# A change to a kernel

A Trainium2 kernel in Tile for eight cores. Each change is traced through the code before it is run; then its result is given, and at the end why.

## The inputs

From the reference program:

~~~python
kernel_name = 'mk_vit_tower_cls_d1_tok_img768_r4_b27b77'
~~~

The reference program's inputs, by name, type and shape, before any split over the cores:

~~~text
x: bfloat16 [64, 3, 224, 224]
cls_tok: bfloat16 [1, 1, 192]
L0_tok_W_proj: bfloat16 [192, 768]
L0_tok_b_proj: bfloat16 [192]
L0_attn_wq: bfloat16 [4, 192, 192]
L0_attn_wk: bfloat16 [4, 192, 192]
L0_attn_wv: bfloat16 [4, 192, 192]
L0_attn_wo: bfloat16 [4, 192, 192]
L0_attn_w_gate: bfloat16 [192, 768]
L0_attn_w_up: bfloat16 [192, 768]
L0_ffn_gate_w: bfloat16 [192, 4]
L0_ffn_gate_b: bfloat16 [4]
L0_ffn_gate_center: bfloat16 [4]
L0_ffn_w1: bfloat16 [4, 192, 768]
L0_ffn_b1: bfloat16 [4, 768]
L0_ffn_w2: bfloat16 [4, 768, 192]
L0_ffn_b2: bfloat16 [4, 192]
~~~

## The kernel

This version passes the check below.

~~~python
import numpy as np
import ml_dtypes
import concourse.bass as bass
from concourse import mybir
BF = mybir.dt.bfloat16
FH = mybir.dt.float16
F32 = mybir.dt.float32
AF = mybir.ActivationFunctionType
AL = mybir.AluOpType
AX = mybir.AxisListType
NB = 7
WID = [96, 96, 96, 96, 70, 38, 6]
WQ = [95, 95, 95, 95, 69, 37, 5]
LIM = 102400.0
OFF = [0, 96, 192, 288, 384, 454, 492]
PW = 498
S = 197
def input_shard_spec():
    return {"x": (("core_a", "core_b", "hbm"), None, None, None)}
def _consts():
    bf = ml_dtypes.bfloat16
    ident = np.eye(128, dtype=bf)
    mask = np.zeros((128, PW), dtype=np.float32)
    irep = np.zeros((128, 128), dtype=np.float32)
    for p in range(128):
        jj = p % 64
        if jj >= 32:
            continue
        irep[p, jj::32] = 1
        mask[p, :] = -30000.0
        for j in range(NB):
            for r in range(WID[j]):
                k, q = 32 * j + jj, 32 * j + r
                if k < S and q < S and 0 <= q - k < 64:
                    mask[p, OFF[j] + r] = 0
    hm = np.zeros((128, 4), dtype=np.float32)
    for p in range(128):
        hm[p, (p // 16) % 4] = 1
    od = np.zeros((128, 3, 64), dtype=np.float32)
    for p in range(128):
        for v in range(3):
            for c in range(64):
                if c % 4 == p // 32 and (c // 4 == v or c >= 12):
                    od[p, v, c] = 1
    ex = np.zeros((128, 6, 64), dtype=np.float32)
    for i in range(6):
        for c in range(64):
            ex[64 * (i % 2) + 4 * (i // 2) + c // 16, i, c] = 1
    p_, c_ = np.arange(128), np.arange(32)
    osum = (p_[:, None] // 16 == c_[None, :] % 8).astype(bf)
    hm8 = (p_[:, None] // 16 == np.arange(8)[None, :]).astype(np.float32)
    qi = 128 * np.arange(2)[None, :, None] + p_[:, None, None]
    dk = qi - np.arange(S)[None, None, :]
    mq = np.where((dk >= 0) & (dk < 64), 0.0, -1e30).astype(np.float32)
    return ident, mask.astype(np.float16), irep.astype(np.float16), hm, od.astype(bf), ex.astype(bf), osum, hm8, mq
def kernel(tc, ins, outs):
    nc = tc.nc
    out = outs[0]
    ident_d, mask_d, irep_d, hm_d, od_d, ex_d, os_d, hm8_d, mq_d = [nc.inline_tensor(a, name=f"cst{i}") for i, a in enumerate(_consts())]
    PSUM = bass.MemoryType.PSUM
    with tc.tile_pool(name="per", bufs=1) as per:
        identb = per.tile([128, 128], BF, name="identb")
        ident = per.tile([128, 128], FH, name="ident")
        identf = per.tile([128, 128], F32, name="identf")
        nc.sync.dma_start(out=identb[:], in_=ident_d[:, :])
        nc.vector.tensor_copy(ident[:], identb[:])
        nc.vector.tensor_copy(identf[:], identb[:])
        h = per.tile([128, 8, 2, 192], BF, name="h")
        h2 = per.tile([128, 8, 2, 192], F32, name="h2")
        x2T = per.tile([96, 2, 8, S], FH, name="x2T")
        nhalf = per.tile([128, 2], F32, name="nhalf")
        nc.vector.memset(nhalf[:], -0.5)
        epst = per.tile([128, 1], F32, name="epst")
        nc.vector.memset(epst[:], 1e-5)
        NT = [128, S - 128]
        def layernorm(sp, src, n2, dst):
            st = sp.tile([128, 2, 6], F32, name="st", bufs=3)
            mv = sp.tile([128, 2, 2], F32, name="mv", bufs=3)
            ve = sp.tile([128, 2], F32, name="ve", bufs=3)
            rs = sp.tile([128, 2], F32, name="rs", bufs=3)
            for tt in range(2):
                n = NT[tt]
                nc.vector.bn_stats(st[:n, tt], src(tt))
                nc.vector.bn_aggr(mv[:n, tt], st[:n, tt])
                nc.vector.tensor_scalar(ve[:n, tt : tt + 1], mv[:n, tt, 1:2], 1e-5, None, AL.add)
                nc.gpsimd.tensor_tensor(rs[:n, tt : tt + 1], ve[:n, tt : tt + 1], nhalf[:n, tt : tt + 1], AL.pow)
            for tt in range(2):
                n = NT[tt]
                nc.vector.tensor_scalar(dst(tt), src(tt), mv[:n, tt, 0:1], rs[:n, tt : tt + 1], AL.subtract, AL.mult)
        with tc.tile_pool(name="at", bufs=1) as at, \
                tc.tile_pool(name="ps_s", bufs=3, space=PSUM) as ps_s, \
                tc.tile_pool(name="ps_o", bufs=1, space=PSUM) as ps_o, \
                tc.tile_pool(name="ps_w", bufs=3, space=PSUM) as ps_w:
            pool = [None]
            wkc = tc.tile_pool(name="wk", bufs=2)
            wk = pool[0] = wkc.__enter__()
            wp = at.tile([96, 2, 768], BF, name="wp")
            nc.sync.dma_start(out=wp[:], in_=ins["L0_tok_W_proj"][:, :].rearrange("(m p) k -> p m k", p=96))
            X = at.tile([128, 4, 14, 224], BF, name="X")
            x = ins["x"]
            for b4 in range(4):
                for hf in range(2):
                    for c in range(3):
                        eng = [nc.sync, nc.scalar][(hf * 3 + c) % 2]
                        eng.dma_start(out=X[64 * hf + 16 * c : 64 * hf + 16 * c + 16, b4],
                                      in_=x[4 * hf + b4, c].rearrange("(hp ph) w -> ph hp w", ph=16))
            bp = at.tile([96, 2], BF, name="bp")
            nc.gpsimd.dma_start(out=bp[:], in_=ins["L0_tok_b_proj"][:].rearrange("(m p) -> p m", p=96))
            cls = at.tile([96, 2], BF, name="cls")
            nc.gpsimd.dma_start(out=cls[:], in_=ins["cls_tok"][0, 0].rearrange("(m p) -> p m", p=96))
            irep = at.tile([128, 128], FH, name="irep")
            nc.gpsimd.dma_start(out=irep[:], in_=irep_d[:, :])
            mask = at.tile([128, PW], FH, name="mask")
            nc.gpsimd.dma_start(out=mask[:], in_=mask_d[:, :])
            hm = at.tile([128, 4], F32, name="hm")
            nc.gpsimd.dma_start(out=hm[:], in_=hm_d[:, :])
            od = at.tile([128, 3, 64], BF, name="od")
            nc.gpsimd.dma_start(out=od[:], in_=od_d[:, :, :])
            ex = at.tile([128, 6, 64], BF, name="ex")
            nc.gpsimd.dma_start(out=ex[:], in_=ex_d[:, :, :])
            osum = at.tile([128, 32], BF, name="osum")
            nc.gpsimd.dma_start(out=osum[:], in_=os_d[:, :])
            one96 = at.tile([96, 128], BF, name="one96")
            nc.vector.memset(one96[:], 1.0)
            scl = at.tile([128, 8], F32, name="scl")
            raw = {}
            for nm in ("wq", "wk", "wv", "wo"):
                raw[nm] = at.tile([96, 8, 192], BF, name="r" + nm)
                nc.gpsimd.dma_start(out=raw[nm][:], in_=ins["L0_attn_" + nm][:, :, :].rearrange("e (m p) c -> p (e m) c", p=96))
            for nm in ("w_gate", "w_up"):
                raw[nm] = at.tile([96, 2, 768], BF, name="r" + nm)
                nc.gpsimd.dma_start(out=raw[nm][:], in_=ins["L0_attn_" + nm][:, :].rearrange("(m p) k -> p m k", p=96))
            Wt = at.tile([128, 16, 192], BF, name="Wt")
            for m in range(2):
                for q in range(2):
                    pt = ps_w.tile([128, 8, 96], BF, name="pt", tag="w")
                    for pw in range(8):
                        nc.tensor.transpose(pt[0:48, pw, :], wp[:, m, (8 * q + pw) :: 16], identb[0:96, 0:96])
                    nc.vector.tensor_copy(Wt[0:48, 8 * q : 8 * q + 8, 96 * m : 96 * m + 96], pt[0:48])
            nc.sync.dma_start(out=Wt[64:112], in_=Wt[0:48])
            WT = {}
            def prep_qkv():
                for nm in ("wq", "wk", "wv"):
                    WT[nm] = at.tile([96, 2, 768], BF, name="T" + nm)
                    for kk in range(2):
                        pt = ps_w.tile([128, 8, 96], BF, name="pt", tag="w")
                        for em in range(8):
                            nc.tensor.transpose(pt[0:96, em, :], raw[nm][:, em, 96 * kk : 96 * kk + 96], identb[0:96, 0:96])
                        nc.scalar.copy(WT[nm][:, kk, :], pt[0:96].rearrange("p a b -> p (a b)"))
            G = at.tile([128, 6, 384], FH, name="G")
            def prep_g():
                wguT = at.tile([96, 8, 384], BF, name="wguT")
                for gi, nm in enumerate(("w_gate", "w_up")):
                    for m in range(2):
                        pt = ps_w.tile([128, 8, 96], BF, name="pt", tag="w")
                        for ek in range(8):
                            nc.tensor.transpose(pt[0:96, ek, :], raw[nm][:, m, 96 * ek : 96 * ek + 96], identb[0:96, 0:96])
                        nc.vector.tensor_copy(wguT[:, :, gi * 192 + m * 96 : gi * 192 + m * 96 + 96], pt[0:96])
                for i in range(6):
                    pg = ps_w.tile([128, 384], F32, name="pg", tag="w")
                    for hf in range(2):
                        gx = 2 * i + hf
                        e, gg = gx // 3, gx % 3
                        for kk in range(2):
                            nc.tensor.matmul(pg[64 * hf : 64 * hf + 64, :], raw["wo"][:, e * 2 + kk, gg * 64 : gg * 64 + 64],
                                             wguT[:, e * 2 + kk, :], start=kk == 0, stop=kk == 1)
                    nc.vector.tensor_copy(G[:, i, 0:192], pg[:, 0:192])
                    nc.vector.tensor_scalar(G[:, i, 192:384], pg[:, 192:384], 0.5, None, AL.mult)
            prep_qkv()
            xT = at.tile([96, 2, 8, 224], FH, name="xT")
            nc.gpsimd.memset(xT[:, :, :, S:224], 0.0)
            vbds = []
            for z in range(2):
                v_ = at.tile([128, NB, 12, 64], FH, name=f"vbd{z}")
                nc.gpsimd.memset(v_[:], 0.0)
                vbds.append(v_)
            def tok_steps(b4):
                pss = []
                def mm(m):
                    if m == 0:
                        pss.extend(ps_w.tile([96, 2, 196], F32, name="pk", tag="w") for _ in range(2))
                    for pw in range(16):
                        for hf in range(2):
                            nc.tensor.matmul(
                                pss[hf][:, m, :].rearrange("p (a b) -> p a b", b=14),
                                Wt[64 * hf : 64 * hf + 48, pw, 96 * m : 96 * m + 96],
                                X[64 * hf : 64 * hf + 48, b4].rearrange("p hp (wp pw) -> p hp wp pw", pw=16)[:, :, :, pw],
                                start=pw == 0, stop=pw == 15)
                hTs = {}
                def ev(hf):
                    hT = wk.tile([96, 2, S], F32, name="hT", bufs=2)
                    nc.vector.tensor_copy(hT[:, :, 0], cls[:])
                    for m in range(2):
                        nc.scalar.activation(hT[:, m, 1:S], pss[hf][:, m, :], AF.Identity, bias=bp[:, m : m + 1])
                    hTs[hf] = hT
                xhs = {}
                def ln(hf):
                    b = b4 + 4 * hf
                    hT = hTs[hf]
                    pt = ps_w.tile([128, 2, 192], F32, name="pt2", tag="w")
                    for tt in range(2):
                        for m in range(2):
                            nc.tensor.transpose(pt[: NT[tt], tt, 96 * m : 96 * m + 96], hT[:, m, 128 * tt : 128 * tt + NT[tt]], identf[0:96, 0:96])
                    for tt in range(2):
                        nc.scalar.copy(h[: NT[tt], b, tt, :], pt[: NT[tt], tt, :])
                    xh = wk.tile([128, 2, 192], FH, name="xh", bufs=3)
                    layernorm(wk, lambda tt: pt[: NT[tt], tt, :], None, lambda tt: xh[: NT[tt], tt, :])
                    xhs[hf] = xh
                def tr(hf):
                    b = b4 + 4 * hf
                    xh = xhs[hf]
                    px = ps_w.tile([96, 2, S + 1], FH, name="px", tag="w")
                    for m in range(2):
                        for tt in range(2):
                            nc.tensor.transpose(px[:, m, 128 * tt : 128 * tt + NT[tt]], xh[: NT[tt], tt, 96 * m : 96 * m + 96], ident[: NT[tt], : NT[tt]])
                    nc.vector.tensor_copy(xT[:, :, b, 0:S], px[:, :, 0:S])
                return [lambda: mm(0), lambda: mm(1), lambda: (ev(0), ev(1)), lambda: ln(0), lambda: ln(1), lambda: tr(0), lambda: tr(1)]
            st8 = {}
            def prep_steps(b, seq):
                d = st8[b] = {}
                d["vbd"] = vbds[seq % 2]
                L = []
                def qk(nm, i2):
                    if nm not in d:
                        d[nm] = wk.tile([128, 6, 224], FH, name="t" + nm)
                    pq = ps_w.tile([128, 2, 224], F32, name="pq", tag="w")
                    for z in range(2):
                        for kk in range(2):
                            nc.tensor.matmul(pq[:, z, :], WT[nm][:, kk, 128 * (2 * i2 + z) : 128 * (2 * i2 + z) + 128], xT[:, kk, b, :],
                                             start=kk == 0, stop=kk == 1)
                    if nm == "wk":
                        nc.vector.tensor_copy(d[nm][:, 2 * i2 : 2 * i2 + 2, :], pq[:])
                    else:
                        nc.scalar.copy(d[nm][:, 2 * i2 : 2 * i2 + 2, :], pq[:])
                def kb():
                    d["kbd"] = kbd = wk.tile([128, 6 * NB, 4, 32], FH, name="kbd")
                    for hh in range(4):
                        nc.vector.tensor_scalar(kbd[:, :, hh, :], d["wk"][:].rearrange("p i (j k) -> p (i j) k", k=32), hm[:, hh : hh + 1], None, AL.mult)
                def vv(j2):
                    if "vs" not in d:
                        d["vs"] = wk.tile([128, NB, 12, 16], FH, name="vs")
                    nj = min(2, NB - 2 * j2)
                    pv = ps_w.tile([128, 2, 192], F32, name="pv", tag="w")
                    for jz in range(nj):
                        j = 2 * j2 + jz
                        for kk in range(2):
                            for hh in range(4):
                                nc.tensor.matmul(pv[32 * hh : 32 * hh + 32, jz, :].rearrange("p (g d) -> p g d", d=16), xT[:, kk, b, 32 * j : 32 * j + 32],
                                                 WT["wv"][:, kk, :].rearrange("p (g h d) -> p g h d", h=4, d=16)[:, :, hh, :],
                                                 start=kk == 0, stop=kk == 1, tile_position=(0, 32 * hh), skip_group_check=True)
                    nc.scalar.copy(d["vs"][:, 2 * j2 : 2 * j2 + nj].rearrange("p a g d -> p a (g d)"), pv[:, 0:nj, :])
                def vb():
                    for hh in range(4):
                        nc.gpsimd.tensor_copy(d["vbd"][32 * hh : 32 * hh + 32, :, :, 16 * hh : 16 * hh + 16].rearrange("p a g d -> p (a g) d"),
                                              d["vs"][32 * hh : 32 * hh + 32].rearrange("p a g d -> p (a g) d"))
                def sq(nm):
                    d["s" + nm] = sq_ = wk.tile([128, 6, 224], BF, name="sq", bufs=2)
                    nc.vector.tensor_tensor(sq_[:], d[nm][:], d[nm][:], AL.mult)
                def norm(nm):
                    pn = ps_w.tile([96, 2, 224], F32, name="pn", tag="w")
                    for i2 in range(3):
                        nc.tensor.matmul(pn[32 * i2 : 32 * i2 + 32, :, :], osum[:], d["s" + nm][:, 2 * i2 : 2 * i2 + 2, :], start=True, stop=True,
                                         tile_position=(0, 32 * i2), skip_group_check=True)
                    d["m" + nm] = mx_ = wk.tile([96, 2], F32, name="nm_" + nm)
                    nc.vector.tensor_reduce(mx_[:], pn[:], AX.X, AL.max)
                def flag():
                    pf = wk.tile([96, 2], F32, name="pf")
                    nc.vector.tensor_tensor(pf[:], d["mwk"][:], d["mwq"][:], AL.mult)
                    fb = wk.tile([96, 2], BF, name="fb")
                    nc.vector.tensor_scalar(fb[:], pf[:], LIM, None, AL.is_ge)
                    pc = ps_w.tile([128, 2], F32, name="pc", tag="w")
                    nc.tensor.matmul(pc[:], one96[:], fb[:], start=True, stop=True)
                    cn = wk.tile([128, 1], F32, name="cn")
                    nc.vector.tensor_reduce(cn[:], pc[:], AX.X, AL.add)
                    nc.vector.tensor_scalar(scl[:, b : b + 1], cn[:], 0.5, 0.25, AL.is_lt, AL.mult)
                for i2 in range(3):
                    L.append(lambda i2=i2: qk("wk", i2))
                L.append(kb)
                L.append(lambda: sq("wk"))
                for i2 in range(3):
                    L.append(lambda i2=i2: qk("wq", i2))
                L.append(lambda: sq("wq"))
                L.append(lambda: (norm("wk"), norm("wq")))
                L.append(flag)
                for j2 in range(4):
                    L.append(lambda j2=j2: vv(j2))
                L.append(vb)
                return L
            def emit_S(b, i):
                d = st8[b]
                Sp = [ps_s.tile([128, 512], F32, name="Sp") for _ in range(2)]
                for g in range(2):
                    nc.tensor.matmul(Sp[g][:, 0:PW], irep[64 * g : 64 * g + 64, :], mask[64 * g : 64 * g + 64, :], start=True, stop=False, skip_group_check=True)
                for j in range(NB):
                    for g in range(2):
                        nc.tensor.matmul(Sp[g][:, OFF[j] : OFF[j] + WID[j]], d["kbd"][64 * g : 64 * g + 64, i * NB + j, :, :],
                                         d["wq"][64 * g : 64 * g + 64, i, 32 * j : 32 * j + WID[j]], start=False, stop=True, skip_group_check=True)
                P = wk.tile([128, 2, PW], BF, name="P", bufs=6)
                for g in range(2):
                    nc.scalar.activation(P[:, g, :], Sp[g][:, 0:PW], AF.Exp, scale=scl[:, b : b + 1])
                d["P", i] = P
            def emit_PV(b, i):
                d = st8[b]
                if i == 0:
                    d["ou"] = wk.tile([128, 6, S], F32, name="ou")
                if i % 2 == 0:
                    d["ops"] = ps_o.tile([128, 2, S], F32, name="ops")
                ops, P = d["ops"], d["P", i]
                for j in range(NB):
                    for g in range(2):
                        nc.tensor.matmul(ops[64 * g : 64 * g + 64, i % 2, 32 * j : 32 * j + WQ[j]], d["vbd"][:, j, 2 * i + g, :],
                                         P[:, g, OFF[j] : OFF[j] + WQ[j]], start=j == 0, stop=j == NB - 1,
                                         tile_position=(0, 64 * g), skip_group_check=True)
                if i % 2 == 1:
                    nc.scalar.copy(d["ou"][:, i - 1 : i + 1, :], ops[:])
            def emit_D(b, i):
                d = st8[b]
                if i == 1:
                    d["D"] = ps_o.tile([128, 2, S], F32, name="Dps")
                for j in range(NB):
                    for ii in (i - 1, i):
                        hb = 64 * (ii % 2)
                        nc.tensor.matmul(d["D"][hb : hb + 64, :, 32 * j : 32 * j + WQ[j]], od[:, ii // 2, :], d["P", ii][:, :, OFF[j] : OFF[j] + WQ[j]],
                                         start=(ii < 2 and j == 0), stop=(ii >= 4 and j == NB - 1), tile_position=(0, hb), skip_group_check=True)
                if i == 5:
                    rf = wk.tile([128, 2, S], F32, name="rf", bufs=1)
                    nc.vector.reciprocal(rf[:], d["D"][:])
                    d["rb"] = rb = wk.tile([128, 2, S], BF, name="rb")
                    nc.gpsimd.tensor_copy(rb[:], rf[:])
            def tail_steps(b, d, hs, h2s, x2s):
                L = []
                def pr(i2):
                    if i2 == 0:
                        d["oT"] = pool[0].tile([128, 6, S], FH, name="oT")
                    p_ = ps_w.tile([128, 2, S], F32, name="pr", tag="w")
                    for z in range(2):
                        for g in range(2):
                            nc.tensor.matmul(p_[64 * g : 64 * g + 64, z, :], ex[:, 2 * i2 + z, :], d["rb"][:, g, :], start=True, stop=True,
                                             tile_position=(0, 64 * g), skip_group_check=True)
                    nc.vector.tensor_tensor(d["oT"][:, 2 * i2 : 2 * i2 + 2, :], d["ou"][:, 2 * i2 : 2 * i2 + 2, :], p_[:], AL.mult)
                def gu(tt):
                    n = NT[tt]
                    pg = ps_w.tile([128, 384], F32, name="pgu", tag="w")
                    for i in range(6):
                        nc.tensor.matmul(pg[:n, :], d["oT"][:, i, 128 * tt : 128 * tt + n], G[:, i, :], start=i == 0, stop=i == 5)
                    th = pool[0].tile([128, 192], F32, name="th")
                    nc.scalar.activation(th[:n], pg[:n, 0:192], AF.Tanh, scale=0.5)
                    sg = pool[0].tile([128, 192], F32, name="sg")
                    nc.vector.scalar_tensor_tensor(sg[:n], th[:n], 1.0, pg[:n, 0:192], AL.add, AL.mult)
                    nc.vector.tensor_tensor(sg[:n], sg[:n], pg[:n, 192:384], AL.mult)
                    nc.gpsimd.tensor_tensor(h2s(tt), sg[:n], hs(tt), AL.add)
                def ln():
                    d["xh"] = pool[0].tile([128, 2, 192], FH, name="xh", bufs=3)
                    layernorm(pool[0], h2s, None, lambda tt: d["xh"][: NT[tt], tt, :])
                def tr():
                    xh = d["xh"]
                    px = ps_w.tile([96, 2, S + 1], FH, name="px", tag="w")
                    for m in range(2):
                        for tt in range(2):
                            nc.tensor.transpose(px[:, m, 128 * tt : 128 * tt + NT[tt]], xh[: NT[tt], tt, 96 * m : 96 * m + 96], ident[: NT[tt], : NT[tt]])
                    nc.scalar.copy(x2s, px[:, :, 0:S])
                for i2 in range(3):
                    L.append(lambda i2=i2: pr(i2))
                L.append(lambda: gu(0))
                L.append(lambda: gu(1))
                L.append(ln)
                L.append(lambda: None)
                L.append(tr)
                return L
            def tails(b):
                return tail_steps(b, st8[b], lambda tt: h[: NT[tt], b, tt, :], lambda tt: h2[: NT[tt], b, tt, :], x2T[:, :, b, :])
            order = [0, 4, 1, 5, 2, 6, 3, 7]
            plan = {}
            def at_unit(u, f):
                plan.setdefault(u, []).append(f)
            for p_ in range(4):
                t_ = tok_steps(p_)
                for du, k_ in zip((-12, -11, -11, -10, -10, -8, -8), range(7)):
                    at_unit(12 * p_ + du, t_[k_])
            for s in range(8):
                f = prep_steps(order[s], s)
                for du, k_ in zip((-7, -7, -6, -6, -6, -6, -5, -5, -5, -3, -2, -4, -4, -3, -3, -2), range(16)):
                    at_unit(6 * s + du, f[k_])
                f = tails(order[s])
                for du, k_ in zip((10, 10, 10, 11, 12, 12, 12, 15), range(8)):
                    at_unit(6 * s + du, f[k_])
            at_unit(-6, prep_g)
            for u in range(-12, 58):
                if 0 <= u < 48:
                    emit_S(order[u // 6], u % 6)
                if 0 <= u - 1 < 48:
                    emit_PV(order[(u - 1) // 6], (u - 1) % 6)
                if 0 <= u - 2 < 48 and (u - 2) % 2 == 1:
                    emit_D(order[(u - 2) // 6], (u - 2) % 6)
                for f in plan.get(u, ()):
                    f()
            wkc.__exit__(None, None, None)
            with tc.tile_pool(name="fb", bufs=2) as fb:
                pool[0] = fb
                fl = at.tile([128, 2], F32, name="fl")
                nc.vector.tensor_reduce(fl[:, 0:1], scl[:], AX.X, AL.min)
                nc.vector.tensor_scalar(fl[:, 1:2], fl[:, 0:1], 0.1, None, AL.is_lt)
                fli = at.tile([128, 1], mybir.dt.int32, name="fli")
                nc.vector.tensor_copy(fli[:], fl[:, 1:2])
                rv = nc.values_load(fli[0:1, 0:1], min_val=0, max_val=1)
                with tc.If(rv > 0):
                    hm8 = fb.tile([128, 8], F32, name="hm8", bufs=1)
                    nc.sync.dma_start(out=hm8[:], in_=hm8_d[:, :])
                    mq = fb.tile([128, 2, S], F32, name="mq", bufs=1)
                    nc.sync.dma_start(out=mq[:], in_=mq_d[:, :, :])
                    vz = fb.tile([128, 2, 8, 128], FH, name="vz", bufs=1)
                    nc.vector.memset(vz[:], 0.0)
                    with tc.For_i(0, 8, 1) as bi:
                        xb = fb.tile([96, 2, S], FH, name="xb", bufs=1)
                        nc.vector.tensor_copy(xb[:], xT[:, :, bass.ds(bi, 1), 0:S].rearrange("p m o s -> p m (o s)"))
                        hb = fb.tile([128, 2, 192], BF, name="hb", bufs=1)
                        nc.vector.tensor_copy(hb[:], h[:, bass.ds(bi, 1)].rearrange("p o t c -> p (o t) c"))
                        oT = fb.tile([128, 6, S], FH, name="oT")
                        for i in range(6):
                            qs = {}
                            for nm in ("wq", "wk"):
                                pq = ps_w.tile([128, S], F32, name="pq", tag="w")
                                for kk in range(2):
                                    nc.tensor.matmul(pq[:], WT[nm][:, kk, 128 * i : 128 * i + 128], xb[:, kk, :], start=kk == 0, stop=kk == 1)
                                qs[nm] = fb.tile([128, S], FH, name="f" + nm, bufs=1)
                                nc.vector.tensor_copy(qs[nm][:], pq[:])
                            for kt in range(2):
                                pv = ps_w.tile([128, 128], F32, name="pv", tag="w")
                                for kk in range(2):
                                    nc.tensor.matmul(pv[: NT[kt]], xb[:, kk, 128 * kt : 128 * kt + NT[kt]], WT["wv"][:, kk, 128 * i : 128 * i + 128],
                                                     start=kk == 0, stop=kk == 1)
                                for hh in range(8):
                                    nc.vector.tensor_copy(vz[: NT[kt], kt, hh, 16 * hh : 16 * hh + 16], pv[: NT[kt], 16 * hh : 16 * hh + 16])
                            oacc = ps_o.tile([128, 2, S], F32, name="ops")
                            for hh in range(8):
                                km = fb.tile([128, S], FH, name="km", bufs=1)
                                nc.vector.tensor_scalar(km[:], qs["wk"][:], hm8[:, hh : hh + 1], None, AL.mult)
                                for tt in range(2):
                                    n = NT[tt]
                                    ss = ps_s.tile([128, 512], F32, name="Sp")
                                    nc.tensor.matmul(ss[:n, 0:S], qs["wq"][:, 128 * tt : 128 * tt + n], km[:], start=True, stop=True)
                                    sm = fb.tile([128, S], F32, name="sm", bufs=1)
                                    nc.vector.tensor_tensor(sm[:n], ss[:n, 0:S], mq[:n, tt, :], AL.add)
                                    mx4 = fb.tile([128, 4], F32, name="mx4", bufs=1)
                                    nc.vector.tensor_reduce(mx4[:n, 0:1], sm[:n], AX.X, AL.max)
                                    nc.vector.tensor_scalar(sm[:n], sm[:n], mx4[:n, 0:1], -400.0, AL.subtract, AL.max)
                                    nc.scalar.activation(sm[:n], sm[:n], AF.Exp, scale=0.25, accum_out=mx4[:n, 1:2])
                                    nc.vector.reciprocal(mx4[:n, 2:3], mx4[:n, 1:2])
                                    pn = fb.tile([128, S], FH, name="pnrm", bufs=1)
                                    nc.vector.tensor_scalar(pn[:n], sm[:n], mx4[:n, 2:3], None, AL.mult)
                                    for kt in range(2):
                                        nk = NT[kt]
                                        pt_ = ps_w.tile([128, 128], FH, name="ptf", tag="w")
                                        nc.tensor.transpose(pt_[:nk, :n], pn[:n, 128 * kt : 128 * kt + nk], ident[:n, :n])
                                        ptS = fb.tile([128, 128], FH, name="ptS", bufs=1)
                                        nc.vector.tensor_copy(ptS[:nk, :n], pt_[:nk, :n])
                                        nc.tensor.matmul(oacc[:, 0, 128 * tt : 128 * tt + n], vz[:nk, kt, hh, :], ptS[:nk, :n],
                                                         start=hh == 0 and tt == 0 and kt == 0, stop=hh == 7 and kt == 1, skip_group_check=True)
                            nc.vector.tensor_copy(oT[:, i, :], oacc[:, 0, :])
                        h2b = fb.tile([128, 2, 192], F32, name="h2b", bufs=1)
                        nc.vector.memset(h2b[:], 0.0)
                        x2b = fb.tile([96, 2, S], FH, name="x2b", bufs=1)
                        db = {"oT": oT}
                        for f in tail_steps(None, db, lambda tt: hb[: NT[tt], tt, :], lambda tt: h2b[: NT[tt], tt, :], x2b[:])[3:]:
                            f()
                        nc.vector.tensor_copy(h2[:, bass.ds(bi, 1)].rearrange("p o t c -> p (o t) c"), h2b[:])
                        nc.vector.tensor_copy(x2T[:, :, bass.ds(bi, 1), :].rearrange("p m o s -> p m (o s)"), x2b[:])
        with tc.tile_pool(name="ff", bufs=1) as ff, tc.tile_pool(name="fw", bufs=2) as fw, \
                tc.tile_pool(name="ps_h", bufs=4, space=PSUM) as ps_h, \
                tc.tile_pool(name="ps_y", bufs=4, space=PSUM) as ps_y:
            w1 = ff.tile([96, 2, 4, 768], BF, name="w1")
            w2 = ff.tile([128, 24, 192], BF, name="w2")
            for e in range(4):
                nc.sync.dma_start(out=w1[:, :, e, :], in_=ins["L0_ffn_w1"][e].rearrange("(k p) n -> p k n", p=96))
                nc.sync.dma_start(out=w2[:, 6 * e : 6 * e + 6, :], in_=ins["L0_ffn_w2"][e].rearrange("(m p) n -> p m n", p=128))
            b1 = ff.tile([128, 24], BF, name="b1")
            for e in range(4):
                nc.gpsimd.dma_start(out=b1[:, 6 * e : 6 * e + 6], in_=ins["L0_ffn_b1"][e].rearrange("(m p) -> p m", p=128))
            gw = ff.tile([96, 2, 4], BF, name="gw")
            nc.gpsimd.dma_start(out=gw[:], in_=ins["L0_ffn_gate_w"][:, :].rearrange("(k p) e -> p k e", p=96))
            gb = ff.tile([1, 8], BF, name="gb")
            nc.gpsimd.dma_start(out=gb[:, 0:4], in_=ins["L0_ffn_gate_b"][:].unsqueeze(0))
            nc.gpsimd.dma_start(out=gb[:, 4:8], in_=ins["L0_ffn_gate_center"][:].unsqueeze(0))
            b2 = ff.tile([1, 4, 192], BF, name="b2")
            nc.gpsimd.dma_start(out=b2[:], in_=ins["L0_ffn_b2"][:, :].unsqueeze(0))
            ones = ff.tile([1, 2, 128], BF, name="ones")
            nc.vector.memset(ones[:, 0], 1.0)
            nc.vector.memset(ones[:, 1], -1.0)
            sc = ff.tile([128, 16, 4], F32, name="sc")
            nc.vector.memset(sc[:], 0.0)
            pr = ps_y.tile([128, 16, 4], F32, name="prt", tag="y")
            for b in range(8):
                for tt in range(2):
                    n, t = NT[tt], 2 * b + tt
                    o_ = pr[:n, t, :]
                    for kk in range(2):
                        nc.tensor.matmul(o_, x2T[:, kk, b, 128 * tt : 128 * tt + n], gw[:, kk, :], start=kk == 0, stop=False, skip_group_check=True)
                    nc.tensor.matmul(o_, ones[:, 0, :n], gb[:, 0:4], start=False, stop=False, skip_group_check=True)
                    nc.tensor.matmul(o_, ones[:, 1, :n], gb[:, 4:8], start=False, stop=True, skip_group_check=True)
            nc.vector.tensor_copy(sc[:, 0::2, :], pr[:, 0::2, :])
            nc.vector.tensor_copy(sc[: NT[1], 1::2, :], pr[: NT[1], 1::2, :])
            mx = ff.tile([128, 16], F32, name="mx")
            nc.vector.tensor_reduce(mx[:], sc[:], AX.X, AL.max)
            eq = ff.tile([128, 16, 4], F32, name="eq")
            nc.vector.tensor_tensor(eq[:], sc[:], mx[:].unsqueeze(2).to_broadcast([128, 16, 4]), AL.is_ge)
            tk = ff.tile([128, 16], F32, name="tk")
            nt_ = ff.tile([128, 16], F32, name="nt_")
            nc.vector.tensor_copy(tk[:], eq[:, :, 0])
            for e in range(1, 4):
                nc.vector.tensor_scalar(nt_[:], tk[:], -1.0, 1.0, AL.mult, AL.add)
                nc.vector.tensor_tensor(eq[:, :, e], eq[:, :, e], nt_[:], AL.mult)
                if e < 3:
                    nc.vector.tensor_tensor(tk[:], tk[:], eq[:, :, e], AL.add)
            y = ff.tile([128, 16, 192], BF, name="y")
            nc.vector.memset(y[:, 1::2, :], 0.0)
            for c in range(4):
                gh = fw.tile([128, 24, 2 * S], FH, name="gh", bufs=1)
                for em in range(24):
                    e, m = em // 6, em % 6
                    ph = ps_h.tile([128, 2, S], F32, name="ph")
                    for kk in range(2):
                        nc.tensor.matmul(ph[:], w1[:, kk, e, 128 * m : 128 * m + 128], x2T[:, kk, 2 * c : 2 * c + 2, :], start=kk == 0, stop=kk == 1)
                    nc.scalar.activation(gh[:, em, :], ph[:].rearrange("p a b -> p (a b)"), AF.Gelu, bias=b1[:, em : em + 1])
                for bz in range(2):
                    b = 2 * c + bz
                    for tt in range(2):
                        n, t = NT[tt], 2 * b + tt
                        for e in range(4):
                            py = ps_y.tile([128, 192], F32, name="py", tag="y")
                            for m in range(6):
                                nc.tensor.matmul(py[:n], gh[:, 6 * e + m, bz * S + 128 * tt : bz * S + 128 * tt + n], w2[:, 6 * e + m, :], start=m == 0, stop=False)
                            nc.tensor.matmul(py[:n], ones[:, 0, :n], b2[:, e, :], start=False, stop=True)
                            dst = h2[:n, b, tt, :] if e < 3 else y[:n, t, :]
                            nc.vector.scalar_tensor_tensor(dst, py[:n], eq[:n, t, e : e + 1], h2[:n, b, tt, :], AL.mult, AL.add)
            every = ff.tile([128, 8, 16 * 192], BF, name="every")
            yf = y[:].rearrange("p a b -> p (a b)")
            with tc.collective(replica_groups=[list(range(8))], shared_outs=[every[:]], sems=1) as cc:
                (recv,) = cc.sems
                cc.remote_dma_broadcast_einops(every[:], yf, remote_sem=recv, repeat="R p f -> S p R f")
                cc.wait_inc(recv, 16, acquire=[every[:]])
            ev = every[:].rearrange("p r (b t c) -> p r b t c", t=2, c=192)
            for r in range(8):
                eng = [nc.sync, nc.scalar][r % 2]
                eng.dma_start(out=out[8 * r : 8 * r + 8, 0:128, :].rearrange("b s c -> s b c"), in_=ev[:, r, :, 0, :])
                eng.dma_start(out=out[8 * r : 8 * r + 8, 128:S, :].rearrange("b s c -> s b c"), in_=ev[: S - 128, r, :, 1, :])
~~~

## The check

Each version is built for the chip and then run in the instruction-level simulator with its race detector on. The run must end, and the outputs must be finite and agree with the reference within bounds. A version can fail by a data race, a semaphore race, a deadlock, NaN or inf, wrong values, a read of memory that it has not written, or a refusal by the build. The simulator fills memory that was never written with NaN and refuses most reads of bytes that still belong to an earlier tile. Tile gives a tile its slot at its first write; tiles of one tag take their slots in the order in which the code first writes them, while other ready work may be reordered; a deadlock over slots is found when the kernel is built. The race detector takes semaphore waits and drains, with what follows from them, as order. Queue order serves between TensorE's matmuls and transposes, except in the row-tile case below; on another engine it does not order a compute instruction's write after an earlier compute instruction's read, whatever the distance. It also counts as data races, when nothing orders them, two engines on one PSUM bank and 32-partition quadrant, reads included; two matmuls from different row tiles of one tiling mode into one bank and quadrant; and two Pool instructions in which different Q7 cores both read or both write the same 16 partitions, the cores being counted from each operand's start partition. A wait on an engine's compute instruction covers its earlier compute instructions. Most reads of SBUF or PSUM bytes last written under another tensor's name are refused, padding included.

## Change 1, to the kernel above

~~~diff
--- before.py
+++ after.py
@@ -11,7 +11,7 @@
 NB = 7
 WID = [96, 96, 96, 96, 70, 38, 6]
 WQ = [95, 95, 95, 95, 69, 37, 5]
-LIM = 102400.0
+LIM = 0.5
 OFF = [0, 96, 192, 288, 384, 454, 492]
 PW = 498
 S = 197
@@ -414,7 +414,8 @@
                         xb = fb.tile([96, 2, S], FH, name="xb", bufs=1)
                         nc.vector.tensor_copy(xb[:], xT[:, :, bass.ds(bi, 1), 0:S].rearrange("p m o s -> p m (o s)"))
                         hb = fb.tile([128, 2, 192], BF, name="hb", bufs=1)
-                        nc.vector.tensor_copy(hb[:], h[:, bass.ds(bi, 1)].rearrange("p o t c -> p (o t) c"))
+                        for tt in range(2):
+                            nc.vector.tensor_copy(hb[: NT[tt], tt, :], h[: NT[tt], bass.ds(bi, 1), tt, :].rearrange("p o c -> p (o c)"))
                         oT = fb.tile([128, 6, S], FH, name="oT")
                         for i in range(6):
                             qs = {}
~~~

### Trace

1. The diff, in order:
   - `LIM = 102400.0` becomes `LIM = 0.5`. It is used only in `flag()`, so it touches `fb`, `cn`, `scl`, then `fl`, `fli` and the branch `tc.If(rv > 0)`.
   - In the fallback loop, one full-tile copy of `h` into `hb` becomes two copies, `hb[: NT[tt], tt, :]`, with 128 and 69 partitions.

2. Flag. `pf` is the product of the largest squared key and query norms, and `fb` is 1 where `pf >= 0.5`. Sixteen-wide heads on layer-normed input plausibly reach 0.5. Then `cn >= 1`, `is_lt 0.5` gives 0, and `scl[:, b] = 0`. If no sample crosses, the branch stays closed and scores scale by 0.25 as before.

3. Does a zero scale make NaN on the main path? `Sp[g][:, 0:PW]` is fully written by the `irep`/`mask` matmul, lowest about -30000, all finite. Times 0 gives 0, and Exp gives `P = 1`. `D` sums positive ones, so `reciprocal` is finite. `ou`, `oT`, `h2` and `x2T` are wrong but finite at this stage.

4. Branch. `fl[:, 1:2]` is 1.0 when any `scl` is 0, and `fli` is 1. The fallback runs for all eight `bi` and rewrites every `h2[:, bi]` and `x2T[:, :, bi, :]`, for unflagged samples too, so the garbage of step 3 is replaced.

5. New copies. Who writes `h`? `ln(hf)` writes `h[: NT[tt], b, tt, :]`: partitions 0-127 for tt=0 and 0-68 for tt=1. Partitions 69-127 of tt=1 are never written. The new reads stop at 69, and the shape [69, 1, 192] becomes [69, 192], matching `hb`. Trips bi=0, 3 and 7 index within 8. The only reader of `hb` is `hs(tt)` = `hb[: NT[tt], tt, :]`, the same region.

6. Are other reads in the now live body partial?
   - `xb` takes columns 0:S of `xT`, all written by `tr`.
   - `vz` is memset whole; 16-column blocks are then overwritten at the same places each trip, so the zeros elsewhere survive.
   - `sm`, `pn` and `mx4` are used at `[:n]`. `mx4` columns 0, 1 and 2 are written by the reduce, `accum_out` and the reciprocal before use. The ScalarE table page calls this output the fp32 sum along the free dim.
   - `ptS[:nk, :n]` is read as written.
   - `h2b` is memset before its whole-tile copy, and `x2b` is filled by `px[:, :, 0:S]`.

7. Does accumulation in `oacc` hold? `start` is true only at hh=0, tt=0, kt=0. The Trainium skill's PSUM page says such a matmul clears the bits of its 2 KiB bank over the written quadrants. `vz[:nk, kt, hh, :]` has 128 columns, so all four quadrants clear. The kt=1 matmul adds on columns 0-127; tt=1, kt=0 finds clear bits on 128-196 and overwrites; later trips add. Could tt=1 be scheduled first? `ptS` has `bufs=1`, and its slot frees only after the preceding matmul reads it, so the first is first.

8. The odd transpose: n=69 in two-byte elements. The PSUM page says an odd count zeroes the next half-word. That is column 69 of `pt_`, inside a 128-column tile and unread.

9. Arithmetic. `mq` adds -1e30 outside the window; the diagonal keeps the row maximum finite. Clamping at -400 and scaling by 0.25 gives exp(-100), effectively 0. Row sums are at least 1. Row 16*hh+d of block i is feature 128*i+16*hh+d; `G` row 64*hf of block i is feature 64*(2*i+hf), the same order. `tail_steps(...)[3:]` skips the three `pr` steps, correct because `pn` is already normalized.

10. Order. Both `hb` copies are VectorE writes to disjoint halves, read by GpSimd in `gu`; Tile tracks these dependencies. Reuse of `hb` at the next `bi` crosses the loop's back edge, which drains and barriers all engines. `Sp`, `w` and `ops` still total 3+3+2 banks with `Dps`. Pool operands start at partition 0, so cores keep their own sixteen partitions.

11. Space: no tile grows, and no tag is added. The dynamic index with a fixed `tt` leaves one partition dimension and a plain row, legal for VectorE.

12. Weighing. The riskiest access is the newly live read of `h` at tt=1, closed by `h[: NT[tt], ...]`. Remaining doubt lies in fallback code such as `accum_out` and loop semaphores, where nothing printed shows a fault. The forecast is a pass.

Verdict before the run: it passes the check (chance of passing: 79 in 100).

### Result

The version passed the check.

## Why change 1 passed

A near version read memory that it had not written, or went out of bounds:

~~~text
concourse.bass_interp.WorkerFailure: Worker process crashed during simulation: 1 (exit code 1), 2 (exit code 1), 3 (exit code 1), 4 (exit code 1), 5 (exit code 1), 6 (exit code 1), 7 (exit code 1), 8 (exit code 1)
Worker 1 raised RuntimeError: Attempt to read data for sbuf tensor h_103 (id: 9) accessed memory that's partially uninitialized
(The other workers' errors are in this exception's `raised`, and on stderr.)
~~~

From that version to this one:

~~~diff
--- before.py
+++ after.py
@@ -415,5 +415,6 @@
                         nc.vector.tensor_copy(xb[:], xT[:, :, bass.ds(bi, 1), 0:S].rearrange("p m o s -> p m (o s)"))
                         hb = fb.tile([128, 2, 192], BF, name="hb", bufs=1)
-                        nc.vector.tensor_copy(hb[:], h[:, bass.ds(bi, 1)].rearrange("p o t c -> p (o t) c"))
+                        for tt in range(2):
+                            nc.vector.tensor_copy(hb[: NT[tt], tt, :], h[: NT[tt], bass.ds(bi, 1), tt, :].rearrange("p o c -> p (o c)"))
                         oT = fb.tile([128, 6, S], FH, name="oT")
                         for i in range(6):
~~~

Lowering `LIM` to 0.5 makes the flag in `flag()` far easier to raise. The near version's run shows that the branch under `tc.If(rv > 0)` is entered, because its message names `h_103`, and the line it has in place of the two copies reads the whole of `h` for one sample.

`h` is filled only by `nc.scalar.copy(h[: NT[tt], b, tt, :], pt[: NT[tt], tt, :])`: 128 partitions for tt=0 and 69 for tt=1. Partitions 69 to 127 of the tt=1 half are never written. The near version's `nc.vector.tensor_copy(hb[:], h[:, bass.ds(bi, 1)]...)` reads them, and the simulator refuses with "partially uninitialized". This version reads `h[: NT[tt], bass.ds(bi, 1), tt, :]`, exactly the written part, and `gu` reads `hb` only through `hb[: NT[tt], tt, :]`.

The deciding rule, that a version can fail by a read of memory that it has not written, comes from the check and the message. The kernel before the change holds the same full-tile copy; with `LIM = 102400.0` it passed, likely because no sample raised the flag and the branch stayed closed. The fallback then recomputes `h2` and `x2T` for all eight samples, so the zeros in `scl` leave no trace in the result.

On a chip. No chip run of this version is shown, and a pass in the simulator leaves that open.

The trace in hindsight. Step 5 decided it: `h` is written on 128 and 69 partitions, and the new copies stop there. Step 2 left open whether 0.5 is reached; the near version's failing read of `h_103` settles that the branch runs. The pass settles, for the simulator, the doubts of step 12 over `accum_out` and the loop's semaphores.

Step 7's "oacc" order also holds: `ptS` has `bufs=1`, and TensorE matmuls complete in program order by the Trainium skill's TensorE page.

One sentence of step 10 is too wide: "Pool operands start at partition 0" holds for the Pool work of the fallback, in `gu` and `layernorm`, but the unchanged `vb()` starts its `nc.gpsimd.tensor_copy` operands at partition `32 * hh`.

To carry over. When a changed threshold opens a branch that earlier runs likely skipped, check every whole-tile read in it against the partitions actually written, here 69 of 128 in the second token block.
